# A change to a kernel

A Trainium2 kernel in raw Bass. Each change is traced through the code before it is run; then its result is given, and at the end why.

## The inputs

The reference program's inputs, by name, type and shape:

~~~text
L0_attn_x: float32 [8, 1024, 512]
L0_attn_Wq: float32 [512, 512]
L0_attn_bq: float32 [512]
L0_attn_Wk: float32 [512, 512]
L0_attn_bk: float32 [512]
L0_attn_Wv: float32 [512, 512]
L0_attn_bv: float32 [512]
L0_attn_Wo: float32 [512, 512]
L0_attn_bo: float32 [512]
L0_ffn_fast_b: float32 [16, 16]
L0_ffn_w_fc: float32 [2048, 512]
L0_ffn_w_proj: float32 [512, 2048]
L0_ffn_u: float32 [2048, 16]
L0_ffn_v: float32 [16, 512]
L0_ffn_gate: float32 []
~~~

## The kernel

This version passes the check below. Parts that the changes do not touch are left out, as marked.

~~~python
from contextlib import ExitStack
import concourse.bass as bass
from concourse import mybir
P = 128
BATCH, SEQ, D = 8, 1024, 512
HEADS, HD = 16, 32
HIDDEN, RANK = 2048, 16
WINDOW = 256
STEP = 256
TILES = STEP // P
PER_SEQ = SEQ // STEP
NSTEP = BATCH * PER_SEQ
KD = D // P
KH = HIDDEN // P
GROUP = P // HD
NGROUP = HEADS // GROUP
SLOTS = NGROUP * TILES * GROUP
NKC = WINDOW // P + 1
WIN = NKC * P
RING = 2 * STEP
ST = 3 * HD
HALF = GROUP * TILES // 2
KAPPA = 2.0 ** 15
QK_BITS = 11
LR = 6 * RANK
EXP_LN_SET = "natural_log_exp_and_others"
EPS = 1e-5
XS = 2.0 ** 11
NEG = -1e38
F32, F16, BF16, U32 = mybir.dt.float32, mybir.dt.float16, mybir.dt.bfloat16, mybir.dt.uint32
ALU, ACT, AX = mybir.AluOpType, mybir.ActivationFunctionType, mybir.AxisListType
NAT_SLOT, XT_SLOT = {22: 0}, {39: 0}
A_STATS, STAT_OUT, STAT_IN = {36: 0, 38: 1}, {41: 0}, {44: 0}
A_NORM, A_SPLIT = {46: 0, 48: 1}, {50: 0, 52: 1}
QK_SLOT = {25: (0, 0), 29: (0, 1), 31: (1, 0), 33: (1, 1), 39: (2, 0), 41: (2, 1), 47: (3, 0), 49: (3, 1)}
V_SLOT = {35: (0, 0), 37: (0, 1), 43: (1, 0), 45: (1, 1)}
STACK_SLOT = {21: 0, 29: 1, 37: 2, 44: 3}
XR_SLOT = {19: 0, 20: 1}
WO_SLOT = {18: (0, 0), 19: (0, 1), 21: (1, 0), 23: (1, 1)}
Y_NORM, B_STATS, B_NORM = {23: 0, 27: 1}, {26: 0, 30: 1}, {28: 0, 32: 1}
Z_SLOT = {40: 0}
FF1_SLOT = {44 + 2 * m: m for m in range(8)}
FF2_PIECES = 4
FF2_SLOT = {59: (0, 0), 60: (0, 1), 62: (0, 2), 64: (0, 3), 66: (1, 0), 68: (1, 1), 70: (1, 2), 74: (1, 3)}
PIECES = 8
QK_EARLY = ({25: (0, 0), 26: (0, 1), 27: (1, 0), 28: (1, 1), 29: (2, 0), 30: (2, 1), 64: (3, 0), 65: (3, 1)},
            {39: (0, 0), 40: (0, 1), 41: (1, 0), 42: (1, 1), 43: (2, 0), 44: (2, 1), 45: (3, 0), 46: (3, 1)})
# ... lines 48 to 55 stand in the diff
LAG_T, LAG_TEXP, LAG_MASK, LAG_PV, LAG_OT_HI, LAG_OT_LO = 12, 13, 14, 16, 17, 18
def need(eng, sem, value):
    if isinstance(value, int) and value <= 0:
        return
    eng.wait_ge(sem, value)
def settled_wait(eng, consts, sem, value):
    if not isinstance(value, int):
        value = eng.to_reg(value)
    eng.wait_ge(consts, 1)
    eng.wait_ge(sem, value)
class Iteration:
    def __init__(self, t, p):
        self.t, self.p = t, p
    def has(self, k):
        return not isinstance(self.t, int) or 0 <= self.t + k < NSTEP
    def step(self, k):
        return self.t + k, (self.p + k) % PER_SEQ
def run_iterations(eng, body):
    for t in range(BEGIN, NSTEP + DRAIN):
        body(Iteration(t, t % PER_SEQ))
def due(it, table, slot, lag, base, early=None, late=0):
    for back in range(3):
        if it.has(base - back):
            t, p = it.step(base - back)
            at = slot - lag + back * SLOTS
            entry = early[t].get(at - late) if early and t < 2 else table.get(at)
            if entry is not None:
                yield t, p, entry
def prologue(it, table, slot, lag):
    entry = table.get((it.t - BEGIN) * SLOTS + slot - lag)
    if entry is not None:
        yield entry
def lagged(it, slot, lag):
    j = slot - lag
    back = 0 if j >= 0 else 1
    return (it.has(-back), *it.step(-back), j + back * SLOTS)
def block_of(j):
    return j // (TILES * GROUP), j // GROUP % TILES, j % GROUP
def tile_of(p, i):
    hg, half, r = i // (2 * GROUP), i // GROUP % 2, i % GROUP
    if p:
        return hg, half, r, i
    return (hg, half, r, hg * GROUP + r) if half else None
def tiles_before(t, p):
    return t * 28 - (0, 12, 8, 4)[p]
def tiles_through(t, p, hg):
    if isinstance(t, int) and t < 0:
        return 0
    return tiles_before(t, p) + tile_of(p, 2 * GROUP * hg + 2 * GROUP - 1)[3] + 1
def group_of(tile):
    seq, n = divmod(tile, 112)
    p, n = (0, 2 * n) if n < 16 else (1 + (n - 16) // 32, (n - 16) % 32)
    return (seq * PER_SEQ + p) * NGROUP + n // (2 * GROUP)
def key_chunks(p, qc):
    c = p * TILES + qc
    return [(i, c - NKC + 1 + i) for i in range(NKC) if c - NKC + 1 + i >= 0]
def steps(nc, A, W, out):
    with ExitStack() as ctx:
        def sb(name, shape, dt):
            return ctx.enter_context(nc.sbuf_tensor(name, shape, dt))
        def bank(name):
            return ctx.enter_context(nc.psum_tensor(name, [P, 512], F32))
# ... lines 118 to 139 left out
        PT = sb("PT", [P, NPT, 3, P], F32)
        OT = sb("OT", [P, 2, NGROUP, STEP], F16)
        yb = sb("yb", [P, TILES, D], F32)
        x1 = sb("x1", [P, 2, TILES, D], F32)
        x2T = sb("x2T", [P, 2, KD, STEP], F16)
        z_h, z_m, z6 = (sb(n, [LR, STEP], BF16) for n in ("z_h", "z_m", "z6"))
        z_r = sb("z_r", [LR, STEP], F32)
        r32, sq32 = sb("r32", [P, 2, 2 * STEP], F32), sb("sq32", [P, 2, 2 * STEP], F32)
        r2 = sb("r2", [P, 2, KH, STEP], F16)
        yc = yb
        lnst = sb("lnst", [P, 4, 6], F32)
        lnmv = sb("lnmv", [P, 4, 2], F32)
        lnve = sb("lnve", [P, 4, 1], F32)
        lnrs = sb("lnrs", [P, 4, 2], F32)
        rows_hop = nc.dram_tensor("rows_hop", (2, STEP, 2), F32, kind="Internal").ap()
        x2_hop = nc.dram_tensor("x2_hop", (2, TILES, P, D), F32, kind="Internal").ap()
        qk_hop = nc.dram_tensor("qk_hop", (NGROUP, P, 4 * STEP), F16, kind="Internal").ap()
        Sb = [bank("S0"), bank("S1")]
        Tb, Ob = bank("Tb"), bank("Ob")
        Fb = [bank("F0"), bank("F1")]
        Ab, Cb = bank("Ab"), bank("Cb")
        t1w = W["t1"][:].rearrange("p m k n -> p (m k n)").bitcast(F32)
        t2w = W["t2"][:].rearrange("p a b -> p (a b)").bitcast(F32)
        w_raw = [b[:, h * 4 * D:(h + 1) * 4 * D] for b in (t1w, t2w) for h in range(2)]
        r2w = r2[:].rearrange("p a m n -> p (a m n)")
        PTw = PT[:].rearrange("p t b n -> p (t b n)")
        r2_raw = [r2w.bitcast(F32)[:, h * 4 * D:(h + 1) * 4 * D] for h in range(2)]
        f_raw = [PTw[:, 0:4 * D], PTw[:, 4 * D:8 * D], r2_raw[0], r2_raw[1], r2_raw[0], r2_raw[1], r2_raw[0], r2_raw[1]]
        f_junk = V[:, 6:8].rearrange("p c d -> p (c d)").bitcast(F16)
        f_masks = [b[:].rearrange("p a n -> p (a n)").bitcast(F16).rearrange("p (h w n) -> p h w n", h=2, w=2)[:, h]
                   for b in (sq32, r32) for h in range(2)]
        u_stack = V[:, 4:6].rearrange("p c d -> p (c d)").bitcast(BF16).rearrange("p (m c) -> p m c", m=KH)
        def carve(tile, widths):
            flat, at, out = tile, 0, []
            for w in widths:
                out.append(flat[:, at:at + w])
                at += w
            return out
        u_in, u_sc, u_r, u_part, vp, vsq, idb, idn = carve(
            x1[:].rearrange("p a i d -> p (a i d)"),
            (KH * RANK, KH * RANK, KH * RANK, 3 * KH * RANK // 2, KD * LR, KD * RANK, P // 2, P // 2))
        idb, idn = idb.bitcast(BF16), idn.bitcast(F16)
        u_in, u_sc, u_r = (b.rearrange("p (m r) -> p m r", m=KH) for b in (u_in, u_sc, u_r))
        u_part = u_part.bitcast(BF16).rearrange("p (g m r) -> p g m r", g=3, m=KH)
        vp, vsq = vp.rearrange("p (k c) -> p k c", k=KD), vsq.rearrange("p (k c) -> p k c", k=KD)
        (v_in, idf, idh, fbT, fb6, bqk, gate, red, redA, bnd, p2, inv, vss, pow_in, pow_ex, pow_out, g23, usq, s1, s2p, s2,
         h1, h2, fac, s2c, sW) = carve(
            yb[:].rearrange("p i d -> p (i d)"), (D, P, P // 2, RANK, LR, 2 * KD, 1, 9, 9, 9, 9, 9, 2, 2, 2, 2, 2, KH, KH, 4 * KD,
                                                  KD, 2 * KH, 2 * KD, KH, KD, 4))
        v_in, fbT, fb6 = v_in[0:RANK], fbT[0:RANK], fb6[0:RANK]
        idh = idh.bitcast(F16)
        bqk = bqk.rearrange("p (w c) -> p w c", w=2)
        h1, h2 = h1.rearrange("p (s m) -> p s m", s=2), h2.rearrange("p (s m) -> p s m", s=2)
        x_raw = xa[:].rearrange("p i d -> p (i d)").rearrange("p (k n) -> p k n", k=KD)
        x_first = V[:, 4:8].rearrange("p (t i) d -> p t i d", t=2)
        x_bank = (Tb, Ob)
        def natural_of(t):
            return x_first[:, t] if t < 2 else xa
        def split_source(t, i):
            return x_bank[i][:, :].rearrange("p (k n) -> p k n", k=KD) if t < 2 else x_raw[:, :, i * P:(i + 1) * P]
        def turned_of(t):
            return OT if t == 1 else xT
        names = """w_in0 w_in1 w_in2 w_in3 small0 small1 pool_ready key_rows w_hi w_lo w_scale col_max turned_max
            max_read qk_consts attn_consts f_in0 f_in1 f_in2 f_in3 f_in4 f_in5 f_in6 f_in7 f_sums f_mask f_block f_back neg_ready
            dve_step fac_done pool_step fb6_done vp_full pow_in_done pow_done s2_ready s2_full s2_done u_ready u_block u_back
            xn_in0 xn_in1 xt_in a_nat x_block a_st a_mv a_ve a_rs stat_out stat_in a_sub a_xn a_xh a_xl
            A_full Q_free V_free qk_hi_done qk_lo_done qk_out0 qk_out1 qk_out2 qk_out3 stacked0 stacked1 stacked2 stacked3
            S_full S_done S_exp lse_done isum_done shift_cd shift_a shift_b parts_hi parts_done shift_turned shift_done
            T_full T_exp T_masked PV_done OT_hi OT_lo
            xr_in0 xr_in1 y_st y_mv y_ve y_rs y_n x1_done b_st b_mv b_ve b_rs b_xn b_turned x2_out0 x2_out1 x2_in0 x2_in1 b_xh b_xl
            C_full C_free z_hi z_r1 z_mid z_done F_full0 F_full1 F_free0 F_free1 r2_hi r2_sq r2_lo
            c_st c_mv c_ve c_rs c_n c_out stored0 stored1""".split()
        M = {n: sem(n) for n in names}
        column_bank = (Fb[0], Fb[0], Fb[0], Ob, Cb)
        def x2_blocks(part, i):
            return x2T[:, part, :, i * P:(i + 1) * P].rearrange("p k (a j) -> p k a j", a=GROUP)
        def landed(i):
            return r32[:, i].rearrange("p (a k j) -> p k a j", a=GROUP, k=KD)
        def w_part(w, a):
            return W["w"][:, w, :, a].rearrange("p c k n -> p c (k n)")
        NA = 6
        NC = 3
        NF = 5
        def qk_pos(t, hg):
            return hg if t < 2 else (0, 1, 3, 5)[hg]
        def v_pos(t, i):
            return 4 + i if t < 2 else (2, 4)[i]
        def a_bank(t, pos):
            return Cb if t < 2 and pos % 2 else Ab
        def a_freed(t, pos):
            t, pos = divmod(t * NA + pos, NA)
            for i in range(TILES):
                if pos == v_pos(t, i):
                    return M["V_free"], t * TILES + i + 1
            for hg in range(NGROUP):
                if pos == qk_pos(t, hg):
                    return M["Q_free"], t * NGROUP + hg + 1
        def a_wait(pe, t, pos):
            if t == 2 and pos == 0:
                pe.wait_ge(M["Q_free"], t * NGROUP)
                pe.wait_ge(M["V_free"], t * TILES)
            elif t or pos > 1:
                need(pe, *a_freed(t, pos - (2 if t < 2 else 1)))
        def xrow(ap, t, i):
            if isinstance(t, int):
                r0 = t * STEP + i * P
                return ap[r0:r0 + P, :]
            return ap[bass.ds(t * STEP + i * P, P), :]
        block = ctx.enter_context(nc.Block())
# ... lines 249 to 255 stand in the diff
            def load_turned(t):
                sp.wait_ge(M["a_mv"], (t + 1) * TILES)
                sp.dma_start(x_raw.rearrange("p k n -> p (k n)"), A["xt"][t]).then_inc(M["xt_in"], 16)
            def rows_out(t):
                sp.wait_ge(M["a_rs"], t + 1)
                need(sp, M["stat_in"], (t - 3) * 16)
                sp.dma_start(rows_hop[t % 2].rearrange("(i p) c -> p i c", p=P), amv[:, t % 2]).then_inc(M["stat_out"], 16)
            def rows_in(t):
                sp.wait_ge(M["stat_out"], (t - 1) * 16)
                need(sp, M["a_xn"], (t - 2) * TILES)
                src = rows_hop[t % 2].rearrange("(o s) c -> o (s c)", o=1).to_broadcast([P, 2 * STEP])
                sp.dma_start(xrows[:].rearrange("p s c -> p (s c)"), src).then_inc(M["stat_in"], 16)
            def x2_out(t, i):
                sp.wait_ge(M["b_turned"], t * TILES + i + 1)
                need(sp, M[f"x2_in{i}"], (t - 1) * 16)
                hop = x2_hop[t % 2, i].rearrange("(b i) (a n) -> a i b n", b=GROUP, a=GROUP)
                for a in range(GROUP):
                    sp.dma_start(hop[a], sq32[a * HD:(a + 1) * HD, i].rearrange("p (b n) -> p b n", b=GROUP)
                                 ).then_inc(M[f"x2_out{i}"], 16)
            def x2_in(t, i):
                sp.wait_ge(M[f"x2_out{i}"], (t + 1) * GROUP * 16)
                need(sp, M["r2_lo"], t * (KH // 2) - 1 + i if t else 0)
                sp.dma_start(r32[:, i], x2_hop[t % 2, i]).then_inc(M[f"x2_in{i}"], 16)
            def weights():
                def load_weight(w):
                    sp.dma_start(w_raw[w], A[("Wq", "Wk", "Wv", "Wo")[w]]).then_inc(M[f"w_in{w}"], 16)
                load_natural(0)
                load_weight(0)
                for k, name in enumerate(("bq", "bk")):
                    sp.dma_start(bqk[:, k, :], A[name]).then_inc(M["small0"], 16)
                load_weight(1)
                load_natural(1)
                load_weight(2)
                sp.dma_start(W["bv"][:], A["bv"].rearrange("(a d) -> a d", a=1).to_broadcast([P, D])).then_inc(M["small1"], 16)
                sp.dma_start(W["bo"][:], A["bo"].rearrange("(a d) -> a d", a=1).to_broadcast([P, D])).then_inc(M["small1"], 16)
                sp.dma_start(u_in, A["u"].rearrange("(m p) r -> p m r", p=P)).then_inc(M["small1"], 16)
                sp.dma_start(v_in, A["v"]).then_inc(M["small1"], 16)
# ... lines 293 to 298 stand in the diff
                    sp.wait_ge(M["key_rows"], 3)
                sp.wait_ge(M["shift_turned"], n + 1)
                need(sp, M["T_full"], tiles_through(t - 1, (p - 1) % PER_SEQ, hg))
                rows = turned[ST:ST + 2 * GROUP].rearrange("p (o a) n -> p o (a n)", o=1)
                sp.dma_start(QK3[ST:ST + 2 * GROUP, hg * GROUP:(hg + 1) * GROUP, 0, :],
                             rows.to_broadcast([2 * GROUP, GROUP, STEP])).then_inc(M["shift_done"], 16)
            def stage(t, hg):
                sp.wait_ge(M["qk_hi_done"], t * NGROUP + hg + 1)
                sp.wait_ge(M["qk_lo_done"], t * NGROUP + hg + 1)
                need(sp, M[f"stacked{hg}"], t * 6 * 16)
                sp.dma_start(qk_hop[hg], qkp[:, hg % 2].rearrange("p w a n -> p (w a n)")).then_inc(M[f"qk_out{hg}"], 16)
            def stack(t, p, hg):
                ring = 1 + p % (RING // STEP)
                sp.wait_ge(M[f"qk_out{hg}"], (t + 1) * 16)
                need(sp, M["T_full"], tiles_through(t - 1, (p - 1) % PER_SEQ, hg))
                pieces = qk_hop[hg].rearrange("(r i) (j n) -> i r j n", r=GROUP, n=STEP)
                for term, parts_of in enumerate(((0, 2), (0, 3), (1, 2))):
                    for block, j in zip((0, ring), parts_of):
                        sp.dma_start(QK3[term * HD:(term + 1) * HD, hg * GROUP:(hg + 1) * GROUP, block, :],
                                     pieces[:, :, j]).then_inc(M[f"stacked{hg}"], 16)
            def body(it):
                for s in range(SLOTS):
                    ok, t, p, j = lagged(it, s, LAG_SHIFT)
                    if ok and j % 8 == 7:
                        place_shift(t, p, j // 8)
                    for t, p, _ in due(it, STAT_IN, s, 0, 3):
                        if t > 1:
                            rows_in(t)
                    for t, p, _ in due(it, STAT_OUT, s, 0, 3):
                        if t > 1:
                            rows_out(t)
                    for t, p, i in due(it, B_NORM, s, 3, -1):
                        x2_in(t, i)
                    for t, p, i in due(it, B_NORM, s, 1, -1):
                        x2_out(t, i)
                    for t, p, _ in due(it, XT_SLOT, s, 0, 3):
# ... lines 335 to 341 stand in the diff
                    for t, p, (hg, w) in due(it, QK_SLOT, s, 4, 2, QK_EARLY, 3):
                        if w == 1:
                            stage(t, hg)
                    for t, p, hg in due(it, STACK_SLOT, s, 0, 1):
                        if t > 0:
                            stack(t, p, hg)
                    for t, p, (i, piece) in due(it, FF2_SLOT, s, 6, -1):
                        if piece == FF2_PIECES - 1:
                            sp.wait_ge(M["c_out"], t * TILES + i + 1)
                            sp.dma_start(xrow(out, t, i), yc[:, i, :]).then_inc(M[f"stored{i}"], 16)
                    for t, p, i in due(it, XR_SLOT, s, 0, -1):
                        if t == 0:
                            sp.wait_ge(M["u_block"], 2)
                        need(sp, M["c_out"], (t - 2) * TILES + i + 1)
                        sp.dma_start(x1[:, p % 2, i, :], xrow(A["x"], t, i)).then_inc(M[f"xr_in{i}"], 16)
            weights()
            run_iterations(sp, body)
            for i in range(TILES):
                sp.wait_ge(M[f"stored{i}"], 16 * NSTEP)
        @block.tensor
        def _(pe):
            def turn_columns(k, cols):
                pe.wait_ge(M["col_max"], k + 1)
                need(pe, M["max_read"], k)
                if k == 3:
                    pe.wait_ge(M["a_xl"], 2 * TILES)
                for j, c in enumerate(cols):
                    mm = pe.transpose(column_bank[k][:, j * P:(j + 1) * P], c.to_broadcast([P, P]), idf)
                mm.then_inc(M["turned_max"], 1)
            def turn_x(t, i):
                pe.wait_ge(M["a_nat"], t * TILES + i + 1)
                need(pe, M["a_xl"], t * TILES)
                for k in range(KD):
                    mm = pe.transpose(x_bank[i][:, k * P:(k + 1) * P], x_first[:, t, i, k * P:(k + 1) * P], idf)
                mm.then_inc(M["x_block"], 1)
            def weights():
                pe.wait_ge(M["pool_ready"], 2)
                turn_columns(0, [red[:, 0:1]])
                for i in range(TILES):
                    turn_x(0, i)
                turn_columns(1, [red[:, c:c + 1] for c in range(1, 4)])
            def turn_piece(n, q):
                g = 4 * n + q
                pe.wait_ge(M["f_mask"], g + 1)
                if g == 0:
                    pe.wait_ge(M["pool_ready"], 3)
                    pe.wait_ge(M["neg_ready"], 1)
                    pe.wait_ge(M["max_read"], 3)
                need(pe, M["f_back"], g - 1)
                for j in range(KD):
                    for w, sign in enumerate((idh, idn)):
                        mm = pe.matmul(Fb[g % 2][:, j * P:(j + 1) * P], f_masks[g % 4][:, w, j * P:(j + 1) * P], sign,
                                       start=(w == 0), stop=(w == 1), skip_group_check=True)
                mm.then_inc(M["f_block"], 1)
            def turn_factors(h):
                pe.wait_ge(M["u_ready"], 1)
                if h == 0:
                    pe.wait_ge(M["pool_ready"], 4)
                    pe.wait_ge(M["max_read"], 5)
                else:
                    pe.wait_ge(M["u_back"], 1)
# ... lines 403 to 476 left out
            def values(t, i, half):
                if half == 0:
# ... lines 479 to 481 left out
                    pe.wait_ge(M["a_xl"], t * TILES + i + 1)
# ... lines 483 to 488 left out
            def queries_keys(t, hg, w):
                if t == 0 and hg == 0:
                    pe.wait_ge(M["w_lo"], w + 1)
                if w == 0:
                    a_wait(pe, t, qk_pos(t, hg))
                    pe.wait_ge(M["a_xl"], (t + 1) * TILES)
# ... lines 495 to 562 left out
            def body(it):
                for s in range(SLOTS):
# ... lines 565 to 585 left out
                    for q in range(4):
                        for n in prologue(it, PIECE_SLOT, s, 7 + q):
# ... lines 588 to 611 left out
        def _(act):
# ... lines 613 to 685 left out
            def a_hi(t, i):
                if t < 2:
                    act.wait_ge(M["x_block"], t * TILES + i + 1)
                else:
                    act.wait_ge(M["a_xn"], (t - 2) * TILES + i + 1)
                    act.wait_ge(M["A_full"], t * NA if t > 2 else NA)
                cols = slice(i * P, (i + 1) * P)
                act.activation(turned_of(t)[:, 0, :, cols], split_source(t, i), ACT.Copy).then_inc(M["a_xh"], 1)
# ... lines 694 to 727 left out
            def body(it):
                for s in range(SLOTS):
# ... lines 730 to 749 left out
                    for n in prologue(it, PIECE_LOAD, s, 0):
                        load_piece(n)
                    for q in range(4):
                        for n in prologue(it, PIECE_SLOT, s, 8 + q):
# ... lines 754 to 760 left out
                    for q in range(4):
                        for n in prologue(it, PIECE_SLOT, s, q):
# ... lines 763 to 778 left out
        def _(v):
# ... lines 780 to 883 left out
                c = W["c"]
                if k == 0:
                    then(v.tensor_reduce(red[:, 8:9], s1, AX.X, ALU.max))
                    v.wait_ge(M["vp_full"], 1)
                    then(v.tensor_copy(vp.rearrange("p k c -> p (k c)"), Cb[:, 0:KD * LR]))
                    then(v.tensor_tensor(vsq, vp[:, :, 0:RANK], vp[:, :, 0:RANK], ALU.mult))
                    v.tensor_reduce(vss[:, 0:1], vsq, AX.XY, ALU.add).then_inc(M["col_max"], 1)
                if k == 1:
                    read_columns(4, redA[:, 8:9], 0, 1, ALU.max)
                    read_columns(4, vss[:, 1:2], 1, 2, ALU.add).then_inc(M["max_read"], 1)
                    v.wait_ge(M["max_read"], 5)
                    v.tensor_tensor(pow_in[:, 0:1], redA[:, 7:8], vss[:, 1:2], ALU.mult)
                    v.scalar_tensor_tensor(g23[:, 0:1], gate, -1.0, gate, ALU.mult, ALU.max)
                    v.tensor_copy(pow_in[:, 1:2], vss[:, 1:2]).then_inc(M["pow_in_done"], 1)
                if k == 2:
                    v.wait_ge(M["pow_in_done"], 1)
                    v.wait_ge(M["pow_done"], 1)
                    v.tensor_scalar(bnd[:, 7:8], pow_out[:, 1:2], 1.01, None, ALU.mult)
                    then(v.scalar_tensor_tensor(g23[:, 1:2], g23[:, 0:1], 23.0, pow_out[:, 0:1], ALU.mult, ALU.mult))
                    then(v.scalar_tensor_tensor(bnd[:, 8:9], redA[:, 8:9], 1.01 * D, g23[:, 1:2], ALU.mult, ALU.add))
                    inverse_powers(7, 9)
                    v.tensor_scalar(c[:, 8:9], inv[:, 8:9], 2.0 ** 6 / XS, None, ALU.mult)
                    v.tensor_tensor(c[:, 9:10], p2[:, 8:9], p2[:, 8:9], ALU.mult)
                    v.tensor_scalar(c[:, 10:11], inv[:, 7:8], 2.0 ** 14, None, ALU.mult)
                    v.tensor_scalar(c[:, 11:12], p2[:, 7:8], 2.0 ** -14, gate, ALU.mult, ALU.mult)
                    then(v.reciprocal(fac, s1))
                if k == 3:
                    v.tensor_scalar(W["c1"][:], s1, c[:, 8:9], None, ALU.mult)
                    v.tensor_scalar(fac, fac, c[:, 11:12], None, ALU.mult)
                    then(v.tensor_scalar(vp, vp, c[:, 10:11], None, ALU.mult), "fac_done")
                    then(v.tensor_copy(W["v"][:, 0], vp))
                    v.tensor_tensor(W["v"][:, 1], vp, W["v"][:, 0], ALU.subtract)
                if k == 6:
                    v.tensor_scalar(s2c, s2, c[:, 9:10], 2.0 ** -12, ALU.mult, ALU.mult).then_inc(M["s2_ready"], 1)
                if k == 7:
                    v.wait_ge(M["s2_full"], 1)
                    v.tensor_copy(W["s2"][:], Fb[0][:, :]).then_inc(M["s2_done"], 1)
            def masked_scores(t, p, j):
                hg, qc, r = block_of(j)
                c0 = key_chunks(p, qc)[0][0] * P
                need(v, M["S_exp"], t * SLOTS + j - (1 if j < SLOTS % NSM else NSM - 1))
                if j % 8 == 0:
                    need(v, M["shift_a"], t * NGROUP + hg - 1)
                settled_wait(v, W["consts"], M["S_full"], t * SLOTS + j + 1)
                v.tensor_tensor_reduce(Sm[:, j % NSM, c0:WIN], Sb[j % 2][:, c0:WIN], W["mask"][:, c0:WIN],
                                       W["c"][:, 3:4], 3e38, ALU.add, ALU.min,
                                       nmax[:, hg % 2, j % 8:j % 8 + 1]).then_inc(M["S_done"], 1)
            def turn_shift(t, hg):
                n = t * NGROUP + hg
                v.wait_ge(M["parts_done"], n + 1)
                need(v, M["shift_done"], n * 16)
                for q in range(GROUP):
                    ins = v.transpose(turned[ST:P, :, q * HD:(q + 1) * HD], parts[q * HD:(q + 1) * HD])
                ins.then_inc(M["shift_turned"], 1)
            def out_lo(t, hg):
                v.wait_ge(M["OT_hi"], t * NGROUP + hg + 1)
                v.tensor_tensor(OT[:, 1, hg, :], Ob[:, 0:STEP], OT[:, 0, hg, :], ALU.subtract).then_inc(M["OT_lo"], 1)
            def ln_stats(k, row, x, n):
                v.bn_stats(lnst[:, row, :], x).then_inc(M[k + "_st"], 1)
                settled_wait(v, W["consts"], M[k + "_st"], n + 1)
                v.bn_aggr(lnmv[:, row, :], lnst[:, row, :]).then_inc(M[k + "_mv"], 1)
                v.wait_ge(M[k + "_mv"], n + 1)
            def a_stats(t, i):
                n = t * TILES + i
                if i == 0:
                    v.wait_ge(M[f"xn_in{t % 2}"], (t // 2 + 1) * 16)
                    need(v, M["stat_out"], (t - 3) * 16)
                v.bn_stats(lnst[:, 0, :], natural_of(t)[:, i, :]).then_inc(M["a_st"], 1)
                v.wait_ge(M["a_st"], n + 1)
                v.bn_aggr(amv[:, t % 2, i, :], lnst[:, 0, :]).then_inc(M["a_mv"], 1)
                v.wait_ge(M["a_mv"], n + 1)
                if i == TILES - 1:
                    v.tensor_scalar(ave[:, t % 2, :], amv[:, t % 2, :, 1], EPS, XS ** -2, ALU.add,
                                    ALU.mult).then_inc(M["a_ve"], 1)
            def a_rows(t, i):
                v.wait_ge(M["a_rs"], t + 1)
                x = x_first[:, t, i]
                v.tensor_scalar(x, x, amv[:, t, i, 0:1], amv[:, t, i, 1:2], ALU.subtract, ALU.mult).then_inc(M["a_nat"], 1)
            def a_lo(t, i):
                v.wait_ge(M["a_xh"], t * TILES + i + 1)
                cols = slice(i * P, (i + 1) * P)
                v.tensor_tensor(turned_of(t)[:, 1, :, cols], split_source(t, i), turned_of(t)[:, 0, :, cols],
                                ALU.subtract).then_inc(M["a_xl"], 1)
            def v_evacuate(t, p, i):
                v.wait_ge(M["A_full"], t * NA + v_pos(t, i) + 1)
                if t == 2 and i == 0:
                    v.wait_ge(M["u_block"], 2)
                need(v, M["PV_done"], (t - 2) * NGROUP)
                v.scalar_tensor_tensor(V[:, p * TILES + i, :], a_bank(t, v_pos(t, i))[:, :], W["c"][:, 2:3], W["bv"][:],
                                       ALU.mult, ALU.add).then_inc(M["V_free"], 1)
            def qk_hi(t, hg):
                v.wait_ge(M["Q_free"], t * NGROUP + hg + 1)
                if hg > 1:
                    v.wait_ge(M[f"qk_out{hg - 2}"], (t + 1) * 16)
                else:
                    need(v, M[f"qk_out{hg + 2}"], t * 16)
                v.tensor_copy(qkp[:, hg % 2, :, 0], qk32[:, hg % 2]).then_inc(M["qk_hi_done"], 1)
            def y_evacuate(t, i):
                v.wait_ge(M["C_full"], t * NC + i + 1)
                need(v, M[f"stored{i}"], (t - 1) * 16)
                v.scalar_tensor_tensor(yb[:, i], Cb[:, :], W["c"][:, 4:5], W["bo"][:], ALU.mult,
                                       ALU.add).then_inc(M["C_free"], 1)
            def y_stats(t, i):
                n = t * TILES + i
                v.wait_ge(M["C_free"], t * TILES + i + 1)
                ln_stats("y", 1, yb[:, i], n)
                v.tensor_scalar(lnve[:, 1, :], lnmv[:, 1, 1:2], EPS, None, ALU.add).then_inc(M["y_ve"], 1)
            def y_norm(t, i):
                n = t * TILES + i
                v.wait_ge(M["y_rs"], n + 1)
                v.tensor_scalar(yb[:, i], yb[:, i], lnmv[:, 1, 0:1], lnrs[:, 1, 0:1], ALU.subtract,
                                ALU.mult).then_inc(M["y_n"], 1)
            def b_stats(t, p, i):
                n = t * TILES + i
                v.wait_ge(M["x1_done"], n + 1)
                ln_stats("b", 2, x1[:, p % 2, i, :], n)
                v.tensor_scalar(lnve[:, 2, :], lnmv[:, 2, 1:2], EPS, XS ** -2, ALU.add,
                                ALU.mult).then_inc(M["b_ve"], 1)
            def b_norm(t, p, i):
                n = t * TILES + i
                v.wait_ge(M["b_rs"], n + 1)
                v.tensor_scalar(yb[:, i], x1[:, p % 2, i, :], lnmv[:, 2, 0:1], lnrs[:, 2, 0:1], ALU.subtract,
                                ALU.mult).then_inc(M["b_xn"], 1)
            def b_turn(t, i):
                n = t * TILES + i
                v.wait_ge(M["b_xn"], n + 1)
                need(v, M["r2_lo"], t * (KH // 2) - 1 + i if t else 0)
                v.transpose(sq32[:, i].rearrange("p (b k j) -> p k b j", b=GROUP, k=KD),
                            yb[:, i].rearrange("p (k b j) -> p k b j", k=KD, b=GROUP)).then_inc(M["b_turned"], 1)
            def b_lo(t, i):
                v.wait_ge(M["b_xh"], t * TILES + i + 1)
# ... lines 1015 to 1044 left out
            def body(it):
                for s in range(SLOTS):
# ... lines 1047 to 1108 left out
                            a_lo(t, i)
                    for w in prologue(it, {VALUE_SCALE: 2}, s, 6):
                        weight_lo(w)
                    for w in prologue(it, {VALUE_SCALE: 2}, s, 8):
                        value_consts()
                    for w in prologue(it, {WO_SCALE: 3}, s, 0):
                        output_max()
                    for w in prologue(it, {WO_SCALE: 3}, s, 6):
                        output_scale()
                    for w in prologue(it, {WO_SCALE: 3}, s, 10):
                        weight_lo(w)
                    for n in prologue(it, PIECE_SLOT, s, 4):
                        thresholds(n)
                    for q in range(4):
                        for n in prologue(it, PIECE_SLOT, s, 5 + q):
                            ternary(n, q)
                    for k in prologue(it, CONST_SLOT, s, 0):
                        ffn_consts(k)
            weights()
            run_iterations(v, body)
        @block.gpsimd
        def _(g):
            def rstd(k, row, n):
                g.wait_ge(M[k + "_ve"], n + 1)
                g.tensor_tensor(lnrs[:, row, 0:1], lnve[:, row, :], W["nhalf"][:], ALU.pow).then_inc(M[k + "_rs"], 1)
            zero = g.to_reg(0.0)
            def a_rstd(t):
                g.wait_ge(M["a_ve"], t + 1)
                g.tensor_tensor(amv[:, t % 2, :, 1], ave[:, t % 2, :], W["nhalf"][:].to_broadcast([P, TILES]),
                                ALU.pow).then_inc(M["a_rs"], 1)
            def a_norm(t, i):
                n = (t - 2) * TILES + i
                g.wait_ge(M["stat_in"], (t - 1) * 16)
                g.wait_ge(M["xt_in"], (t - 1) * 16)
                x = x_raw[:, :, i * P:(i + 1) * P]
                mean, rs = (xrows[:, i * P:(i + 1) * P, c].rearrange("p (k n) -> p k n", k=1).to_broadcast([P, KD, P])
                            for c in range(2))
                g.tensor_tensor(x, x, mean, ALU.subtract).then_inc(M["a_sub"], 1)
                g.wait_ge(M["a_sub"], n + 1)
                g.tensor_tensor(x, x, rs, ALU.mult).then_inc(M["a_xn"], 1)
            def weights():
                g.memset(W["nhalf"][:], -0.5).then_inc(W["consts"], 1)
                g.memset(idf, 0.0)
                g.memset(W["mask"][:], 0.0)
                g.memset(W["zsel"][:], -1.0)
                g.memset(W["ksel"][:], 0.0)
                g.memset(parts[:], 0.0)
                g.memset(pow_ex, 0.5).then_inc(M["pool_ready"], 1)
                g.wait_ge(M["pool_ready"], 1)
                g.affine_select(out=idf, in_=idf, compare_op=ALU.not_equal, fill=1.0, base=0,
                                pattern=[[-1, P]], channel_multiplier=1).then_inc(M["pool_ready"], 1)
                g.wait_ge(M["pool_ready"], 2)
                g.tensor_copy(idh, idf).then_inc(M["pool_ready"], 1)
                g.tensor_copy(idb, idf).then_inc(M["pool_ready"], 1)
                a_rstd(0)
                m0, m2 = W["mask"][:, 0:P], W["mask"][:, WIN - P:WIN]
                g.affine_select(out=m0, in_=m0, compare_op=ALU.is_gt, fill=NEG, base=0,
                                pattern=[[1, P]], channel_multiplier=-1)
                g.affine_select(out=m2, in_=m2, compare_op=ALU.is_ge, fill=NEG, base=0,
                                pattern=[[-1, P]], channel_multiplier=1)
                for col, group in ((0, 3), (1, 5)):
                    zs = W["zsel"][:, col:col + 1]
# ... lines 1171 to 1177 stand in the diff
                    last.then_inc(M["key_rows"], 1)
                    g.wait_ge(M["key_rows"], part + 1)
                g.memset(QK3[ST:P, :, 0, :], 0.0)
                for h in range(HEADS):
                    r = h % GROUP
                    last = g.tensor_copy(QK3[ST:P, h, 1:, :].rearrange("p b n -> p (b n)"),
# ... lines 1184 to 1189 stand in the diff
                    ins.then_inc(M["pool_step"], 1)
                    g.wait_ge(M["pool_step"], n)
                if k == 4:
                    g.wait_ge(M["fac_done"], 1)
                    step(g.tensor_tensor(u_sc, u_in, fac.rearrange("p (m o) -> p m o", o=1).to_broadcast([P, KH, RANK]),
                                         ALU.mult), 1)
                    step(g.tensor_copy(u_part[:, 0], u_sc), 2)
                    step(g.tensor_tensor(u_r, u_sc, u_part[:, 0], ALU.subtract), 3)
                if k == 5:
                    g.memset(u_stack[:, :, LR:P], 0.0)
                    step(g.tensor_copy(u_part[:, 1], u_r), 4)
                    step(g.tensor_tensor(u_part[:, 2], u_r, u_part[:, 1], ALU.subtract), 5)
                    for n, part in enumerate((0, 1, 2, 0, 1, 0)):
                        last = g.tensor_copy(u_stack[:, :, n * RANK:(n + 1) * RANK], u_part[:, part])
                    last.then_inc(M["u_ready"], 1)
            def shift_parts(t, hg):
                n = t * NGROUP + hg
                grp = nmax[:, hg % 2, :].rearrange("p (a r) -> p a r", a=TILES)
                lses, sms, ism = (b[:, hg % 2, :].rearrange("p (a r) -> p a r", a=TILES) for b in (lse, sums, isum))
                g.wait_ge(M["isum_done"], n + 1)
                g.tensor_tensor(shift_c[:], sms, ism, ALU.mult)
                g.tensor_tensor(shift_d[:], grp, lses, ALU.subtract).then_inc(M["shift_cd"], 1)
                g.wait_ge(M["shift_cd"], n + 1)
                g.tensor_tensor(shift[:], shift_d[:], shift_c[:], ALU.subtract).then_inc(M["shift_a"], 1)
                g.wait_ge(M["shift_a"], n + 1)
                scale = W["c"][:, 13:14].rearrange("p (a r) -> p a r", r=1).to_broadcast([P, TILES, GROUP])
                g.tensor_tensor(shift_u[:], shift[:], scale, ALU.mult).then_inc(M["shift_b"], 1)
                g.wait_ge(M["shift_b"], n + 1)
                need(g, M["shift_turned"], n)
                g.tensor_tensor(parts[:, :, 0:GROUP], shift[:], scale, ALU.mult).then_inc(M["parts_hi"], 1)
                g.wait_ge(M["parts_hi"], n + 1)
                g.tensor_tensor(parts[:, :, GROUP:2 * GROUP], shift_u[:], parts[:, :, 0:GROUP],
                                ALU.subtract).then_inc(M["parts_done"], 1)
            def mask_tile(t, p, i):
                hg, half, r, n = tile_of(p, i)
                settled_wait(g, W["consts"], M["T_exp"], tiles_before(t, p) + n + 1)
                blk = PT[:, (tiles_before(t, p) + n) % NPT, 0:3:2, :]
                if half == 0:
                    g.affine_select(out=blk, in_=blk, compare_op=ALU.is_gt, fill=zero, base=0,
                                    pattern=[[0, 2], [-1, P]], channel_multiplier=1).then_inc(M["T_masked"], 1)
                else:
                    g.affine_select(out=blk, in_=blk, compare_op=ALU.is_ge, fill=zero, base=0,
                                    pattern=[[0, 2], [1, P]], channel_multiplier=-1).then_inc(M["T_masked"], 1)
            def qk_lo(t, hg):
                g.wait_ge(M["qk_hi_done"], t * NGROUP + hg + 1)
                g.tensor_tensor(qkp[:, hg % 2, :, 1], qk32[:, hg % 2], qkp[:, hg % 2, :, 0],
                                ALU.subtract).then_inc(M["qk_lo_done"], 1)
            def first_residual(t, p, i):
                n = t * TILES + i
                g.wait_ge(M["y_n"], n + 1)
                g.wait_ge(M[f"xr_in{i}"], (t + 1) * 16)
                g.tensor_tensor(x1[:, p % 2, i, :], yb[:, i], x1[:, p % 2, i, :], ALU.add).then_inc(M["x1_done"], 1)
            def square(t, m):
                g.wait_ge(M[f"F_free{m % 2}"], t * NF + m // 2 + 1)
                need(g, M["r2_lo"], t * (KH // 2) + m - 1)
                g.tensor_tensor(sq32[:, m % 2], r32[:, m % 2], r32[:, m % 2], ALU.mult).then_inc(M["r2_sq"], 1)
            def second_residual(t, p, i):
                n = t * TILES + i
                g.wait_ge(M["c_n"], n + 1)
                g.tensor_tensor(yc[:, i, :], yc[:, i, :], x1[:, p % 2, i, :], ALU.add).then_inc(M["c_out"], 1)
            def body(it):
                for s in range(SLOTS):
# ... lines 1252 to 1257 left out
                    for t, p, i in due(it, A_STATS, s, 2, 3):
                        if t > 1 and i == TILES - 1:
                            a_rstd(t)
# ... lines 1261 to 1338 left out
~~~

## The check

Each version is built for the chip and then run in the instruction-level simulator with its race detector on. The run must end, and the outputs must be finite and agree with the reference within bounds. A version can fail by a data race, a semaphore race, a deadlock, NaN or inf, wrong values, a read of memory that it has not written, or a refusal by the build. The simulator fills memory that was never written with NaN and refuses most reads of bytes that still belong to an earlier tile.

## Change 1, to the kernel above

~~~diff
--- before.py
+++ after.py
@@ -48,8 +48,8 @@
 V_EARLY = ({66: (0, 0), 67: (0, 1), 68: (1, 0), 69: (1, 1)}, {47: (0, 0), 48: (0, 1), 49: (1, 0), 50: (1, 1)})
 FIRST_STACK = {35: 0, 37: 1, 39: 2, 75: 3}
 SECOND_X, VALUE_SCALE, WO_SCALE = 24, 25, 62
-PIECE_SLOT = {34: 0, 60: 1, 66: 2, 73: 3, 80: 4, 87: 5, 95: 6, 103: 7}
-PIECE_LOAD = {75: 4, 82: 5, 89: 6, 96: 7}
+PIECE_SLOT = {58: 0, 64: 1, 69: 2, 76: 3, 81: 4, 88: 5, 94: 6, 100: 7}
+PIECE_LOAD = {78: 4, 85: 5, 90: 6, 97: 7}
 CONST_SLOT = {86: 0, 89: 1, 91: 2, 92: 3, 93: 4, 94: 5, 113: 6, 115: 7}
 BEGIN, DRAIN = -2, 3
 LAG_EXP, LAG_PARTS, LAG_SHIFT, LAG_PLACE = 1, 2, 4, 5
@@ -249,7 +249,7 @@
         @block.sync
         def _(sp):
             def load_natural(t):
-                if t > 1:
+                if t > 2:
                     sp.wait_ge(M["a_xl"], t * TILES)
                 rows = A["x"][t * STEP:(t + 1) * STEP, :].rearrange("(i p) d -> p i d", p=P)
                 sp.dma_start(natural_of(t)[:], rows).then_inc(M[f"xn_in{t % 2}"], 16)
@@ -293,6 +293,7 @@
                 sp.dma_start(fbT, A["fast_b"]).then_inc(M["small1"], 16)
                 sp.dma_start(gate, A["gate"].rearrange("(a b) -> a b", a=1).to_broadcast([P, 1])).then_inc(M["small1"], 16)
                 load_weight(3)
+                load_natural(2)
             def place_shift(t, p, hg):
                 n = t * NGROUP + hg
                 if n == 0:
@@ -335,7 +336,7 @@
                         if t > 1:
                             load_turned(t)
                     for t, p, _ in due(it, NAT_SLOT, s, 0, 3):
-                        if t > 1:
+                        if t > 2:
                             load_natural(t)
                     for hg in prologue(it, FIRST_STACK, s, 0):
                         stack(0, 0, hg)
@@ -1171,7 +1172,6 @@
                     last = g.affine_select(out=zs, in_=zs, compare_op=ALU.is_ge, fill=0.0, base=-group * RANK,
                                            pattern=[[0, 1]], channel_multiplier=1)
                 last.then_inc(M["pool_ready"], 1)
-                a_rstd(1)
                 for part in range(2):
                     last = g.affine_select(out=W["ksel"][:], in_=W["ksel"][:], compare_op=ALU.not_equal, fill=KAPPA,
                                            base=-ST - part * GROUP, pattern=[[-1, GROUP]], channel_multiplier=1)
@@ -1184,6 +1184,7 @@
                                          W["ksel"][ST:P, r:r + 1].to_broadcast([P - ST, RING]))
                 last.then_inc(M["key_rows"], 1)
                 g.wait_ge(M["key_rows"], 3)
+                a_rstd(1)
                 g.wait_ge(M["qk_consts"], 1)
             def low_rank_factors(k):
                 def step(ins, n):
~~~

### Trace

1. The diff, in order.
 - `PIECE_SLOT` and `PIECE_LOAD`: the eight pieces move, touching `f_raw`, `f_masks`, `Fb` and `f_junk`.
 - `load_natural`: the `a_xl` wait now holds only for t > 2. Touches `xa`, `xn_in0`.
 - sync `weights()`: `load_natural(2)` is added after `load_weight(3)`.
 - sync `body`: the `NAT_SLOT` load now runs for t > 2.
 - gpsimd: `a_rstd(1)` moves from before the `ksel` selects to after the wait `key_rows >= 3`. Touches `amv`, `ave`, `a_rs`.

2. Piece timing. Prologue slots count from iteration -2 with `SLOTS` = 4*2*4 = 32, so slot 64 starts iteration 0. `ternary(n, q)` runs at offsets 5 to 8: piece 0 at 63..66, piece 1 at 69..72, piece 7 at 105..108.
 Does reuse of the raw buffers stay in order? Piece 4 takes `r2_raw[0]` after piece 2: 69+8 = 77, load at 78. Piece 5 after piece 3: 84, load 85. Piece 6 after 4: 89, load 90. Piece 7 after 5: 96, load 97. Each load slot follows its last reader's slot; the body of `load_piece` is left out.

3. Do pieces 0 and 1 in `PTw` meet the first probability tiles? For p = 0 the first tile is half 1, j = 4, so its transposed scores come at slot 64+4+12 = 80 and its exp at 81. Piece 1's last ternary is at 72. Tile scores also need the shift rows of group 0, whose last scores block is j = 7 (slot 71 or later), followed by the statistics chain and `turn_shift` on the vector engine. The printed slots leave a margin; the exact waits of the T product are left out.
 The masks live in `sq32` and `r32`. `b_turn` for t = 0 belongs to iteration 1, slot 28 or later, which is 124 or later, against 108 for the last ternary. This margin holds too.

4. `a_rstd(1)`. Could its move close a cycle? It waits `a_ve >= 2`, given by the vector engine after `a_stats(1, 1)`. The three `key_rows` increments come from gpsimd's own `affine_select` and copy work and need nothing from `a_rows(1)`. It still stands before `qk_consts >= 1`, so a vector queue that runs `a_rows(1)` before giving `qk_consts` is still served. It comes later, but no cycle appears in the printed lines.

5. Bytes of `xa`. For t < 2 `natural_of` gives `x_first`, and `split_source` gives the banks `Tb` and `Ob`; `xa` appears first for t = 2. `load_turned(2)` waits `a_mv >= 6`, hence after `a_stats(2, 1)` has read `xa`. The printed prologue scratch is carved from `x1`, `yb`, `V`, `PT`, `r2`, `sq32` and `r32`, none of it `xa`. Early bytes in `xa` therefore do no visible harm.

6. Semaphore of the same load. `then_inc(M[f"xn_in{t % 2}"], 16)`: t = 0 and t = 2 both raise `xn_in0`. The waits are `(t // 2 + 1) * 16`: 16 for t = 0, 32 for t = 2.
 Before the change, `load_natural(2)` waited `a_xl >= 4`. That count needs `a_xh`, which needs `x_block`, then `a_nat`, then `a_rs`, then `a_ve`, thus a finished `a_stats(0, ·)`. The wait for 16 had passed before load 2 could issue.

7. Does anything replace that edge? Sync `weights()` prints in full across the kernel and the hunk: `load_natural(0)`, weight 0, `bq`/`bk`, weight 1, `load_natural(1)`, weight 2, the small loads, weight 3, `load_natural(2)`. `load_weight` holds no wait, and `if t > 2` skips the only wait of `load_natural`. So load 2 issues with load 0 possibly still in flight and `a_stats(0, 0)` possibly not yet past `xn_in0 >= 16`.
 Could queue order supply it? The Trainium skill's DMA page says completion is not FIFO per issuing engine, and that two in-flight DMAs sharing one semaphore can let a wait pass on the later one's partial counts. For example, 10 counts from load 0 and 6 from load 2 make 16 while part of `x_first[:, 0]` has not landed.

8. Other sharers show no such overlap. `w_in0..3` are separate per weight. `xn_in1` takes load 1, then load 3, which still waits `a_xl >= 6`, past `a_stats(1)`. Only `xn_in0` has two unordered producers with an intermediate wait at 16. The wait at 32 needs both loads and is sound.

9. Forecast. The piece slots, `xa` bytes and `a_rstd(1)` show no fault in printed lines. The wait `xn_in0 >= 16` can be met by increments of two different DMAs, an ordering fault present on every schedule because no wait separates them. It arises in the prologue, before any output. A read of unfinished `x_first` is its possible consequence; the semaphore fault comes first. The doubt left is whether the detector credits same-queue DMAs with order.

Verdict before the run: it fails with a semaphore race (chance of passing: 12 in 100).

### Result

The version failed with a semaphore race.

~~~text
SemaphoreRace: SP (I-66) increments semaphore 143:xn_in0 from 16 to 32 and is not ordered after DVE (I-34634)'s wait for it >= 16, which can be met by SP (I-52) (incremented it to 16) and also by this update: on hardware the wait may pass after either.
~~~

## Trying a fix

Steps 7 and 8 found this fault. SP I-52 is the load of t = 0 and I-66 that of t = 2, both on `xn_in0`; DVE I-34634 waits for 16. A repair must order I-66 after I-52's increments; a wait on SP does so without restoring the dropped `a_xl` wait.

~~~diff
--- before.py
+++ after.py
@@ -294,4 +294,5 @@
                 sp.dma_start(gate, A["gate"].rearrange("(a b) -> a b", a=1).to_broadcast([P, 1])).then_inc(M["small1"], 16)
                 load_weight(3)
+                sp.wait_ge(M["xn_in0"], 16)
                 load_natural(2)
             def place_shift(t, p, hg):
~~~

With the wait on SP, only the load of t = 0 can bring `xn_in0` to 16, and the increments of the second load follow all those that the vector wait counts. The awaited load is first on SP and waits for nothing, so no cycle can form. `xn_in1` keeps its `a_xl` wait, and the later wait for 32 counts both loads. The remaining risk is a fault in the moved piece slots or `a_rstd(1)` that rests on left-out lines. Chance of passing: 85 in 100.

The patched version passed the check.

The run confirms that one wait on SP is enough for the check; on a chip the patched version was not run. It cures the fault: the second update now follows the increments that the vector wait counts. The word "must" before the run was too strict: a semaphore of its own for load 2, with the vector engine's waits recounted, would also be enough. Given up is the overlap of the loads of t = 0 and t = 2, and SP's later work waits too. Load 2 stays early. The wait could also stand in `load_natural` for t = 2.

## Why change 1 failed

Among DMA increments like these, a wait for at least a count tolerates an increment that it did not count only when that increment is ordered after the wait, or after the increments that the wait counted. Before the change, `if t > 1` gave load 2 the wait `a_xl >= 4`, which followed `a_stats(0, ·)`.

A chip is exposed too (not run): `bn_stats` could read unfinished `x_first[:, 0]`.

The trace in hindsight. The forecast before the change's run was right. Steps 6 and 7 decided it and hold. Step 5's list of scratch is incomplete: `w_raw` is carved from `W["t1"]` and `W["t2"]`, which are not `xa` either. Step 3 ends the life of the masks at the last ternary, but `turn_piece` still reads them at offsets 7 to 10, up to slot 110, which is also before 124. Step 8's "Only" reaches past the printed waits: `small0` and `small1` also take several loads, and their waits are left out. Recounted: piece 7's last ternary is at 100+8 = 108, the first tile exp falls at 64+4+13 = 81, `b_turn` starts at 96+28 = 124, and all agree. The result settles the doubt of step 9: the checker gives no credit for both loads being issued by SP. Steps 2, 3 and 4 rest partly on left-out lines (`load_piece`, the T product's waits, the vector queue's order). The patched version keeps those changes and passed, so in the simulator they do no harm.

To carry over. When a DMA is issued earlier and loses its wait, list every other DMA that raises the same semaphore and check that each wait for a smaller count, or the increments it counts, still comes before the new increment. A free destination buffer does not establish that.
